# A change to a kernel

A Trainium2 kernel in raw Bass. Each change is traced through the code before it is run; then its result is given, and at the end why.

## The inputs

From the reference program:

~~~python
kernel_name = 'mk_hybrid_d2_jaxref_r8_e9b8e3'
~~~

The reference program's inputs, by name, type and shape:

~~~text
L0_attn_a_x: float32 [4, 1024, 128]
L0_attn_a_ln_gamma: float32 [128]
L0_attn_a_ln_beta: float32 [128]
L0_attn_a_W_up: float32 [128, 128]
L0_attn_a_b_up: float32 [128]
L0_attn_a_conv_w: float32 [64, 1, 3]
L0_attn_a_conv_b: float32 [64]
L0_attn_a_W_delta: float32 [64, 64]
L0_attn_a_b_delta: float32 [64]
L0_attn_a_W_B: float32 [64, 32]
L0_attn_a_W_C: float32 [64, 32]
L0_attn_a_A_log: float32 [64, 32]
L0_attn_a_D: float32 [64]
L0_attn_a_W_down: float32 [64, 128]
L0_attn_a_b_down: float32 [128]
L0_attn_b_W: float32 [128, 128]
L0_ffn_w_router: float32 [128]
L0_ffn_W_qkv: float32 [384, 128]
L0_ffn_W_out: float32 [128, 128]
L0_ffn_g1: float32 [128]
L0_ffn_g2: float32 [128]
L0_ffn_W1: float32 [341, 128]
L0_ffn_W2: float32 [341, 128]
L0_ffn_W3: float32 [128, 341]
L1_attn_a_WQ: float32 [128, 128]
L1_attn_a_WK: float32 [128, 128]
L1_attn_a_WV: float32 [128, 128]
L1_attn_a_WO: float32 [128, 128]
L1_attn_b_ln_g: float32 [128]
L1_attn_b_ln_b: float32 [128]
L1_attn_b_W_in: float32 [512, 128]
L1_attn_b_W_x: float32 [96, 256]
L1_attn_b_W_dt: float32 [256, 64]
L1_attn_b_b_dt: float32 [256]
L1_attn_b_W_out: float32 [128, 256]
L1_attn_b_conv_w: float32 [256, 1, 4]
L1_attn_b_conv_b: float32 [256]
L1_attn_b_A_log: float32 [256, 16]
L1_attn_b_D_param: float32 [256]
L1_attn_b_alpha: float32 [1]
L1_ffn_wqkv: float32 [2, 128, 1536]
L1_ffn_q_scale: float32 [2, 64]
L1_ffn_k_scale: float32 [2, 64]
L1_ffn_wo: float32 [2, 512, 128]
L1_ffn_ln_g: float32 [2, 128]
L1_ffn_ln_b: float32 [2, 128]
L1_ffn_w1: float32 [2, 128, 682]
L1_ffn_b1: float32 [2, 682]
L1_ffn_w2: float32 [2, 341, 128]
L1_ffn_b2: float32 [2, 128]
~~~

## The kernel

This version passes the check below. Parts that the changes do not touch are left out, as marked.

~~~python
from contextlib import ExitStack
import numpy as np
import concourse.bass as bass
from concourse import mybir
F32 = mybir.dt.float32
BF16 = mybir.dt.bfloat16
U32 = mybir.dt.uint32
ALU = mybir.AluOpType
ACT = mybir.ActivationFunctionType
AX_X = mybir.AxisListType.X
P = 128
D = 128
BATCH, SEQ = 4, 1024
TOK = BATCH * SEQ
TILES = TOK // P
TPB = SEQ // P
# ... lines 17 to 21 left out
        self.sem, self.base = sem, 0
    def at(self, n):
        return self.base + n
# ... lines 25 to 33 left out
def layernorm(k, second_eps=None, sp_first=None, turn=None):
# ... lines 35 to 38 left out
    stats, moments, added, rstd, shift, by_dve, by_act, taken = [k.count("ln_" + n) for n in names]
    turned = [k.count(f"ln_turned{u}") for u in range(2 * BATCH)] if turn else []
# ... lines 41 to 46 left out
    with ExitStack() as mem:
# ... lines 48 to 56 left out
        def place(u):
            return turn[0][:, (u // 2) * turn[1] + turn[2] + (u % 2) * BANK:][:, 0:BANK]
        block = mem.enter_context(nc.Block())
        @block.vector
        def _(dve):
# ... lines 62 to 88 left out
            if turn:
                for u in (4, 5):
                    dve.wait_ge(turned[u].sem, turned[u].at(1))
# ... lines 92 to 97 left out
        def _(act):
            def normal(u):
                q = u // 2
                act.wait_ge(shift.sem, shift.at(q + 1))
                for t in range(HALF * u, HALF * (u + 1)):
                    if second_eps is not None:
                        z = act.activation(k.ZZ[:, t, :], X[:, t, :], ACT.Identity, scale=RSTD2[:, t:t + 1], bias=SHIFT[:, t:t + 1])
                    else:
                        z = act.activation(Z[:, k.zindex(t), :], X[:, t, :], ACT.Identity, scale=RSTD[:, t:t + 1], bias=SHIFT[:, t:t + 1])
                z.then_inc(by_act.sem, 1)
            def take(u):
                act.wait_ge(turned[u].sem, turned[u].at(1))
# ... lines 110 to 113 left out
            elif turn:
# ... lines 115 to 124 left out
        if turn:
            @block.tensor
            def _(pe):
                for u in (0, 1, 2, 4, 5, 3, 6, 7):
# ... lines 129 to 134 left out
                    mm.then_inc(turned[u].sem, 1)
# ... lines 136 to 154 left out
    if turn:
        for t in turned:
            t.passed(1)
        taken.passed(2 * BATCH)
def scan(k, batches, halves_n, delta, du, parts, rows, stored, sel, a_col, fold, diag, u, out, gate, spare):
    nc = k.nc
    J, U = 16, 4
# ... lines 162 to 164 left out
    lane_in = [k.count(f"scan_lane_in{s}") for s in range(U)]
# ... lines 166 to 168 left out
    for s in credited:
        s.passed(U)
    runs = [(b, hf) for b in range(batches) for hf in range(halves_n)]
    with ExitStack() as mem:
# ... lines 173 to 188 left out
        def steps(eng, body, begin=None):
            for o in range(len(runs)):
                if begin:
                    begin(o)
                with eng.Fori(0, J // U - 2) as jj:
                    for s in range(U):
                        body(o, jj * U + s, s)
                for j in range(J - 2 * U, J):
                    body(o, j, j % U)
        @block.sync
        def _(sp):
            for s in credited:
                sp.sem_inc(s.sem, U)
            sp.wait_ge(*stored)
            def body(o, j, s):
                sp.wait_ge(input_up.sem, input_up.at(o * J + j - U + 1))
                for place, source in rows(runs[o][0], j):
                    sp.dma_start(b_lane[place, s % U, :], source).then_inc(lane_in[s % U].sem, 16)
# ... lines 207 to 248 left out
        def _(pool):
            def weigh_rest(o, j, s):
# ... lines 251 to 254 left out
                pool.tensor_tensor(weight[:, s % 2, MAIN:SEQ], state[s % U][:, MAIN:SEQ], c_rest[:, s % 2], ALU.mult).then_inc(
                    weighted_rest.sem, 1)
            def product(o, j, s):
                i = o * J + j
                pool.wait_ge(lane_in[s % U].sem, lane_in[s % U].at((i - s % U + U) * (16 * pieces // U)))
                pool.wait_ge(scanned.sem, scanned.at(i - 1))
                pool.tensor_tensor(inputs[:, s % 2], b_lane[:, s % U], du(*runs[o]), ALU.mult).then_inc(input_up.sem, 1)
# ... lines 262 to 269 left out
        def _(dve):
            def scan_step(o, j, s):
# ... lines 272 to 274 left out
                dve.tensor_tensor_scan(state[s % U], decay(s), inputs[:, s % 2], 0.0, ALU.mult, ALU.add).then_inc(
# ... lines 276 to 280 left out
            def body(o, j, s):
# ... lines 282 to 287 left out
                dve.tensor_tensor(weight[:, s % 2, 0:MAIN], state[s % U][:, 0:MAIN], two(2)[:, 0:MAIN], ALU.mult).then_inc(
# ... lines 289 to 296 left out
    for s in lane_in:
        s.passed(n * J // U * 16 * pieces)
def mamba_small(k):
    nc, w = k.nc, k.w
    DI, NS, KC = 64, 32, 3
    layernorm(k, second_eps=1e-5, sp_first=k.load_first)
    first_weights(k)
    A = k.arena
    FT = A[1]
    LEFT = k.arena_wide[:, 0:BATCH * (SEQ + KC - 1)].rearrange("p (b t) -> p b t", b=BATCH)
    R = A[3][0:DI].rearrange("p (b t) -> p b t", b=BATCH)
    DELTA = A[1].rearrange("p (b t) -> p b t", b=BATCH)
    U = A[0].rearrange("p (b t) -> p b t", b=BATCH)
    DU = A[2].rearrange("p (b t) -> p b t", b=BATCH)
    TMP = A[4].rearrange("p (s t) -> p s t", t=SEQ)
    PARTS = A[5].bitcast(BF16)[:, 0:BATCH * SEQ].rearrange("p (b t) -> p b t", b=BATCH)
    REST = A[5][:, 2 * SEQ:4 * SEQ].rearrange("p (s t) -> p s t", t=SEQ)
# ... lines 314 to 330 stand in the diff
    with nc.Block() as block:
        @block.sync
        def _(sp):
            sp.dma_start(selt[:, :], k.dram["c_sel1"]).then_inc(loaded.sem, 16)
            k.load_later(sp, later)
            sp.wait_ge(loaded.sem, loaded.at(16))
            for b in range(BATCH):
                sp.wait_ge(x_in.sem, x_in.at(b + 1))
                sp.dma_start(kept[b], XT[b][NPART:P, :]).then_inc(stored.sem, 16)
            sp.wait_ge(later.sem, later.at(k.later_loads))
        @block.tensor
        def _(pe):
            def free(item):
                kind, b = item
                if kind == "turn":
                    pe.wait_ge(normed.sem, normed.at(b + 1))
                elif kind == "left":
                    pe.wait_ge(left.sem, left.at(b + 2))
                elif kind == "right":
                    pe.wait_ge(right.sem, right.at(b + 1))
                elif kind == "x":
                    pe.wait_ge(x_in.sem, x_in.at(b + 1))
# ... lines 353 to 359 left out
            for n, item in enumerate(order):
                if n >= 4:
                    free(order[n - 4])
                kind, b = item
                place, normal = two(item), FT[:, b * SEQ:(b + 1) * SEQ]
                if kind == "turn":
                    for j in range(TPB):
                        mm = pe.transpose(place[:, P * j:P * (j + 1)], k.ZZ[:, b * TPB + j, :], k.ident)
                    mm.then_inc(turned.sem, 1)
                elif kind == "left":
                    pe.wait_ge(normed.sem, normed.at(b + 1))
                    product(place, w["up_left2"], normal).then_inc(left_up.sem, 1)
                elif kind == "right":
                    pe.wait_ge(normed.sem, normed.at(b + 1))
                    product(place[0:DI], w["W_up"][:, DI:2 * DI], normal).then_inc(right_up.sem, 1)
                elif kind == "x":
                    pe.wait_ge(u_up.sem, u_up.at(b + 1))
                    product(place, w["cb4"], U[0:DI, b, :]).then_inc(x_up.sem, 1)
                else:
                    pe.wait_ge(u_up.sem, u_up.at(b + 1))
                    product(place, w["delta2"], U[0:DI, b, :]).then_inc(d_up.sem, 1)
        @block.scalar
        def _(act):
            def norm(b):
                act.wait_ge(turned.sem, turned.at(b + 1))
                act.activation(FT[:, b * SEQ:(b + 1) * SEQ], two(("turn", b)), ACT.Identity, scale=w["ln_gamma"],
                               bias=w["ln_beta"]).then_inc(normed.sem, 1)
            def take_left(b):
                act.wait_ge(left_up.sem, left_up.at(b + 1))
                act.activation(LEFT[:, b, KC - 1:], two(("left", b)), ACT.Identity, bias=w["b_left2"]).then_inc(left.sem, 1)
            def gate(b):
                act.wait_ge(right_up.sem, right_up.at(b + 1))
                act.activation(R[:, b, :], two(("right", b))[0:DI], ACT.Silu, bias=w["b_right"]).then_inc(right.sem, 1)
            def channels(b):
                act.wait_ge(conv.sem, conv.at(KC * (b + 1)))
                act.activation(U[:, b, :], TMP[:, b], ACT.Silu, bias=w["conv_b2"]).then_inc(u_up.sem, 1)
            def take_x(b):
                act.wait_ge(x_up.sem, x_up.at(b + 1))
                act.wait_ge(added.sem, added.at(b + 1))
                act.activation(XT[b], two(("x", b)), ACT.Copy).then_inc(x_in.sem, 1)
            def sizes(b):
                act.wait_ge(d_up.sem, d_up.at(b + 1))
                act.activation(TMP[:, b], two(("d", b)), ACT.Abs, bias=w["b_delta2"]).then_inc(size.sem, 1)
            def decays(b):
                act.wait_ge(size.sem, size.at(b + 1))
                act.activation(TMP[:, b], TMP[:, b], ACT.Exp, scale=-1.0).then_inc(decay.sem, 1)
            act.wait_ge(left.sem, left.at(1))
            norm(0)
            norm(1)
# ... lines 409 to 436 stand in the diff
        @block.vector
        def _(dve):
            def convolve(b):
                acc = TMP[:, b]
                dve.wait_ge(left.sem, left.at(b + 2))
                dve.tensor_scalar(acc, LEFT[:, b, 0:SEQ], w["conv_w2"][:, 0:1], None, ALU.mult).then_inc(conv.sem, 1)
                for tap in range(1, KC):
                    dve.wait_ge(conv.sem, conv.at(KC * b + tap))
                    dve.scalar_tensor_tensor(out=acc, in0=LEFT[:, b, tap:tap + SEQ], scalar=w["conv_w2"][:, tap:tap + 1],
                                             in1=acc, op0=ALU.mult, op1=ALU.add).then_inc(conv.sem, 1)
            def positive(b):
                dve.wait_ge(size.sem, size.at(b + 1))
                dve.tensor_scalar(DELTA[:, b, :], two(("d", b)), w["b_delta2"], 0.0, ALU.add, ALU.max).then_inc(d_taken.sem, 1)
            def two_parts(b):
                s = b % 2
                dve.wait_ge(first.sem, first.at(b + 1))
                if b >= 2:
                    dve.wait_ge(done.sem, done.at(b - 1))
                dve.tensor_tensor(REST[0:NPART, s, :], XT[b][0:NPART], PARTS[0:NPART, b, :], ALU.subtract).then_inc(rest.sem, 1)
                dve.wait_ge(rest.sem, rest.at(b + 1))
                dve.tensor_copy(PARTS[NS:2 * NS, b, :], REST[NS:2 * NS, s, :])
                dve.tensor_copy(PARTS[2 * NS:NPART, b, :], REST[2 * NS:NPART, s, :]).then_inc(mid.sem, 1)
            def third_part(b):
                dve.wait_ge(mid.sem, mid.at(b + 1))
# ... lines 461 to 474 stand in the diff
            two_parts(2)
            positive(3)
            third_part(2)
            two_parts(3)
            third_part(3)
            for b in range(BATCH):
# ... lines 481 to 509 stand in the diff
         lambda b, j: [(slice(DI * n, DI * (n + 1)),
                        kept[b][bass.ds(j + 16 * n, 1)].rearrange("a t -> (a t)").partition_broadcast(DI)) for n in range(2)],
         (stored.sem, stored.at(16 * BATCH)),
         lambda j: selt[:, bass.ds(j * P, P)], lambda hf, j: w["A1"][:, bass.ds(j, 1)], w["fold"], lambda hf: w["D1"],
# ... lines 514 to 520 stand in the diff
    with nc.Block() as block:
        @block.tensor
        def _(pe):
            for b in range(len(batches)):
                if b >= 2:
                    pe.wait_ge(added.sem, added.at(b - 1))
                for j in range(TPB):
                    o = k.bank[2 * (b % 2) + j // 4][:, P * (j % 4):P * (j % 4 + 1)]
                    t = (b * TPB + j) * P
                    for n, (src, wt) in enumerate(zip(sources, weights)):
                        mm = pe.matmul(o, src[:, t:t + P], wt, start=n == 0, stop=n == len(sources) - 1)
                mm.then_inc(up.sem, 1)
        @block.vector
        def _(dve):
            for b, seq in enumerate(batches):
                x = k.X[:, seq * TPB:(seq + 1) * TPB, :]
                y = k.psum[:, 2 * (b % 2) * BANK:(2 * (b % 2) + 2) * BANK].rearrange("p (j d) -> p j d", d=D)
                dve.wait_ge(up.sem, up.at(b + 1))
                if scale is None:
                    dve.tensor_tensor(x, x, y, ALU.add).then_inc(added.sem, 1)
                else:
                    dve.scalar_tensor_tensor(out=x, in0=y, scalar=scale, in1=x, op0=ALU.mult,
                                             op1=ALU.add).then_inc(added.sem, 1)
    for s in (up, added):
        s.passed(len(batches))
def mamba_large(k):
    nc, w = k.nc, k.w
    HV, KC, NS = 2, 4, 16
# ... lines 549 to 551 left out
    PAIR = 2
# ... lines 553 to 560 left out
    def quad(a):
        return a.rearrange("p (h b t) -> p h b t", h=HV, b=PAIR)
    U, DELTA, DU, R = (quad(k.arena[n]) for n in (0, 1, 2, 3))
    LEFT = k.arena_wide[:, 0:HV * PAIR * (SEQ + KC - 1)].rearrange("p (h b t) -> p h b t", h=HV, b=PAIR)
    TMP = quad(k.arena[4])
    REST = k.arena6.rearrange("p (s t) -> p s t", t=SEQ)
    PARTS = k.arena[5].bitcast(BF16)[:, 0:PAIR * SEQ].rearrange("p (b t) -> p b t", b=PAIR)
    kept = nc.dram_tensor("scan_rows_large", (BATCH, NS, SEQ), F32).ap()
    stored = k.count("m7_stored")
    for pair in range(BATCH // PAIR):
        prepare(k, pair, FT, LEFT, XW, SW, U, R, DELTA, DU, TMP, REST, PARTS, HV, PAIR, GAP, NPART, NS,
                kept[pair * PAIR:(pair + 1) * PAIR], stored, loaded)
        scan(k, PAIR, HV, lambda b, hf: DELTA[:, hf, b, :], lambda b, hf: DU[:, hf, b, :],
             lambda b, c: PARTS[0:NPART, b, c * BANK:(c + 1) * BANK],
             lambda b, j: [(slice(0, P), kept[pair * PAIR + b][bass.ds(j, 1)].rearrange("a t -> (a t)").partition_broadcast(P))],
             (stored.sem, stored.at(16 * PAIR * (pair + 1))),
             lambda j: selt[:, bass.ds(j * P, P)], lambda hf, j: w["A7"][:, hf, bass.ds(j, 1)], k.ident,
             lambda hf: w["D7"][:, hf, :], lambda b, hf, c: U[:, hf, b, c * BANK:(c + 1) * BANK],
             lambda b, hf: R[:, hf, b, :], lambda b, hf: R[:, hf, b, :],
             [k.arena[5][:, n * SEQ:(n + 1) * SEQ] for n in (2, 3)])
        project_back(k, [R[:, hf].rearrange("p b t -> p (b t)") for hf in range(HV)],
                     [w["w7_outT"][:, hf, :] for hf in range(HV)], range(pair * PAIR, (pair + 1) * PAIR), w["alpha"])
    mem.close()
def prepare(k, pair, FT, LEFT, XW, SW, U, R, DELTA, DU, TMP, REST, PARTS, HV, PAIR, GAP, NPART, NS, kept, stored, loaded):
    nc, w, bank, psum = k.nc, k.w, k.bank, k.psum
    KC = 4
    names = ("resid", "turned", "normed", "weights", "cleared", "spread", "left_up", "left", "conv", "u", "right_up", "right",
             "x_up", "x_in", "d_up", "size", "decay", "log", "d_taken", "delta", "first", "rest", "mid", "parts")
    (resid, turned, normed, weights, cleared, spread, left_up, left, conv, u_up, right_up, right,
     x_up, x_in, d_up, size, decay, log, d_taken, delta_up, first, rest, mid, done) = [k.count("m7_" + n) for n in names]
    XT = REST[:, 2:2 + PAIR, :]
    order = [("turn", b) for b in range(BATCH)] if pair == 0 else []
    for b in range(PAIR):
        order += [(kind, HV * b + hf) for kind in ("left", "right") for hf in range(HV)]
    order += [("x", 0), ("d", 0), ("d", 1), ("x", 1), ("d", 2), ("d", 3)]
    def two(item):
        s = order.index(item) % 4
        return psum[:, 2 * s * BANK:(2 * s + 2) * BANK]
    with nc.Block() as block:
        @block.sync
        def _(sp):
# ... lines 602 to 606 left out
            for b in range(PAIR):
                sp.wait_ge(x_in.sem, x_in.at(b + 1))
                sp.dma_start(kept[b], XT[NPART:NPART + NS, b, :]).then_inc(stored.sem, 16)
        @block.tensor
        def _(pe):
            def free(item):
                kind, i = item
                if kind == "turn":
                    pe.wait_ge(normed.sem, normed.at(i + 1))
                elif kind == "left":
                    pe.wait_ge(left.sem, left.at(i + 2))
                elif kind == "right":
                    pe.wait_ge(right.sem, right.at(i + 1))
                elif kind == "x":
                    pe.wait_ge(x_in.sem, x_in.at(i + 1))
# ... lines 622 to 624 left out
            def turn(b, place):
                for j in range(TPB):
                    mm = pe.transpose(place[:, P * j:P * (j + 1)], k.ZZ[:, b * TPB + j, :], k.ident)
                mm.then_inc(turned.sem, 1)
            def project(b, q, place):
                if pair == 0:
                    pe.wait_ge(normed.sem, normed.at(b + 1))
                for c in range(2):
                    at = (pair * PAIR + b) * SEQ + c * BANK
                    mm = pe.matmul(place[:, c * BANK:(c + 1) * BANK], w["w7_inT"][:, q * P:(q + 1) * P], FT[:, at:at + BANK], start=True, stop=True)
                return mm
            def of_channels(b, place):
                pe.wait_ge(u_up.sem, u_up.at(HV * (b + 1)))
                if pair == 0:
                    pe.wait_ge(weights.sem, weights.at(3))
                for c in range(2):
                    for hf in range(HV):
                        mm = pe.matmul(place[:, c * BANK:(c + 1) * BANK], XW[:, hf, :], U[:, hf, b, c * BANK:(c + 1) * BANK],
                                       start=hf == 0, stop=hf == HV - 1)
                mm.then_inc(x_up.sem, 1)
            def steps(n, place):
                b, hf = n // HV, n % HV
                pe.wait_ge(x_in.sem, x_in.at(b + 1))
# ... lines 648 to 652 left out
                mm.then_inc(d_up.sem, 1)
            for n, item in enumerate(order):
                if n >= 4:
                    free(order[n - 4])
                kind, i = item
                if kind == "turn":
                    turn(i, two(item))
                elif kind == "left":
                    project(i // HV, i % HV, two(item)).then_inc(left_up.sem, 1)
                elif kind == "right":
                    project(i // HV, HV + i % HV, two(item)).then_inc(right_up.sem, 1)
# ... lines 664 to 668 left out
        def _(act):
            def sizes(b):
                for hf in range(HV):
                    n = HV * b + hf
                    act.wait_ge(d_up.sem, d_up.at(n + 1))
                    act.activation(TMP[:, hf, b, :], two(("d", n)), ACT.Abs, bias=w["b7_dt"][:, hf:hf + 1]).then_inc(size.sem, 1)
# ... lines 675 to 679 left out
            for b in range(PAIR):
                for hf in range(HV):
                    n = HV * b + hf
                    act.wait_ge(right_up.sem, right_up.at(n + 1))
                    act.activation(R[:, hf, b, :], two(("right", n)), ACT.Silu).then_inc(right.sem, 1)
                for hf in range(HV):
                    if b == PAIR - 1 and hf == HV - 1:
                        sizes(0)
                    n = HV * b + hf
                    act.wait_ge(conv.sem, conv.at(KC * (n + 1)))
                    act.activation(U[:, hf, b, :], TMP[:, hf, b, :], ACT.Silu, bias=w["conv7_b"][:, hf:hf + 1]).then_inc(u_up.sem, 1)
            for b in range(PAIR):
                if b:
                    sizes(b)
# ... lines 694 to 697 left out
                for hf in range(HV):
                    n = HV * b + hf
                    act.wait_ge(decay.sem, decay.at(n + 1))
                    act.activation(TMP[:, hf, b, :], TMP[:, hf, b, :], ACT.Ln, bias=1.0).then_inc(log.sem, 1)
        @block.vector
        def _(dve):
            dve.memset(LEFT[:, :, :, 0:KC - 1], 0.0).then_inc(left.sem, 1)
            if pair == 0:
                for b in range(BATCH):
                    dve.wait_ge(turned.sem, turned.at(b + 1))
                    dve.wait_ge(resid.sem, resid.at(b + 1))
                    dve.tensor_scalar(FT[:, b * SEQ:(b + 1) * SEQ], two(("turn", b)), w["ln7_g"], w["ln7_b"], ALU.mult, ALU.add).then_inc(normed.sem, 1)
            def take_x(b):
                dve.wait_ge(x_up.sem, x_up.at(b + 1))
                dve.tensor_copy(XT[:, b, :], two(("x", b))).then_inc(x_in.sem, 1)
            def convolve(n):
                b, hf = n // HV, n % HV
                dve.wait_ge(left_up.sem, left_up.at(n + 1))
                dve.tensor_copy(LEFT[:, hf, b, KC - 1:], two(("left", n))).then_inc(left.sem, 1)
                dve.wait_ge(left.sem, left.at(n + 2))
                acc, taps = TMP[:, hf, b, :], w["conv7_w"][:, hf, :]
                dve.tensor_scalar(acc, LEFT[:, hf, b, 0:SEQ], taps[:, 0:1], None, ALU.mult).then_inc(conv.sem, 1)
                for tap in range(1, KC):
                    dve.wait_ge(conv.sem, conv.at(KC * n + tap))
                    dve.scalar_tensor_tensor(out=acc, in0=LEFT[:, hf, b, tap:tap + SEQ], scalar=taps[:, tap:tap + 1],
                                             in1=acc, op0=ALU.mult, op1=ALU.add).then_inc(conv.sem, 1)
            for n in range(HV * PAIR - 1):
                convolve(n)
            take_x(0)
            convolve(HV * PAIR - 1)
            def positive(b):
                for hf in range(HV):
                    n = HV * b + hf
                    dve.wait_ge(size.sem, size.at(n + 1))
                    dve.tensor_scalar(DELTA[:, hf, b, :], two(("d", n)), w["b7_dt"][:, hf:hf + 1], 0.0, ALU.add, ALU.max).then_inc(d_taken.sem, 1)
            def two_parts(b):
                dve.wait_ge(first.sem, first.at(b + 1))
                dve.tensor_tensor(REST[0:NPART, b, :], XT[0:NPART, b, :], PARTS[0:NPART, b, :], ALU.subtract).then_inc(rest.sem, 1)
                dve.wait_ge(rest.sem, rest.at(b + 1))
                dve.tensor_copy(PARTS[GAP:2 * GAP, b, :], REST[GAP:2 * GAP, b, :])
                dve.tensor_copy(PARTS[2 * GAP:NPART, b, :], REST[2 * GAP:NPART, b, :]).then_inc(mid.sem, 1)
            def third_part(b):
                dve.wait_ge(mid.sem, mid.at(b + 1))
                dve.tensor_tensor(PARTS[2 * GAP:NPART, b, :], REST[2 * GAP:NPART, b, :], PARTS[2 * GAP:NPART, b, :], ALU.subtract).then_inc(done.sem, 1)
            def sum_up(b):
                for hf in range(HV):
                    n = HV * b + hf
# ... lines 745 to 752 stand in the diff
            third_part(0)
            sum_up(0)
            positive(1)
            two_parts(1)
            third_part(1)
            sum_up(1)
        @block.gpsimd
        def _(pool):
            if pair == 0:
                for b in range(BATCH):
                    pool.tensor_tensor(k.xpart(b), k.xpart(b), k.zpart(b), ALU.add).then_inc(resid.sem, 1)
                pool.memset(SW, 0.0).then_inc(cleared.sem, 1)
# ... lines 765 to 774 stand in the diff
        weights.passed(3)
        cleared.passed(1)
        spread.passed(64)
    for s in (x_up, x_in, first, rest, mid, done):
        s.passed(PAIR)
    for s in (left_up, u_up, right_up, right, d_up, size, decay, log, d_taken, delta_up):
        s.passed(HV * PAIR)
    left.passed(HV * PAIR + 1)
    conv.passed(KC * HV * PAIR)
def in_pairs(eng, n, step, reach=2):
# ... lines 785 to 790 left out
def band_attention(k):
# ... lines 792 to 795 left out
    layernorm(k, turn=(ZT, stride, WIN))
    names = ("qw", "q", "scores", "peak", "probs", "pt", "pts", "o", "inverse", "relu", "added", "cleared", "resid")
    qw, q_up, scores, peak, probs, pt, pts, o_up, inverse, relu, added, cleared, resid = [k.count("band_" + n) for n in names]
    credited = (q_up, pts, relu, added, pt, o_up, inverse)
    with ExitStack() as mem:
# ... lines 801 to 830 left out
        with nc.Block() as block:
# ... lines 832 to 871 left out
            def _(act):
# ... lines 873 to 882 left out
                def step(i, s, ahead, before):
# ... lines 884 to 886 left out
                    act.activation(PR[:, s, WIN:WIN + KEYS], bank[2 + s][:, 0:KEYS], ACT.Exp, bias=low[:, s:s + 1],
# ... lines 888 to 919 left out
            def _(pool):
                for b in range(BATCH):
                    add = pool.tensor_tensor(k.xpart(b), k.xpart(b), k.zpart(b), ALU.add)
                add.then_inc(resid.sem, 1)
def causal_attention(k):
# ... lines 925 to 948 left out
    layernorm(k, turn=(FT, SEQ, 0), sp_first=clear_first)
    inverses = nc.dram_tensor("causal_inverses", (IN, SEQ), F32).ap()
    kept = nc.dram_tensor("causal_parts", (2, BATCH, P, PARTS, SEQ), BF16).ap()
    names = ("qk_up", "first", "second", "left", "third", "v_up", "v_in", "fed", "s1_up", "s1_free", "s2_up", "probs",
             "pv", "vs_in", "o_in", "sums_out", "inverse", "sums_in", "capped", "peak", "split", "zeroed", "inv_kept", "divided", "ready", "packed")
    (qk_up, first, second, left, third, v_up, v_in, fed, s1_up, s1_free, s2_up, probs, pv, vs_in, o_in, sums_out,
# ... lines 955 to 958 left out
    with ExitStack() as mem:
# ... lines 960 to 971 left out
        def load_round(sp, r, s):
            for m in range(2):
# ... lines 974 to 976 left out
                for a in range(PARTS):
                    for c in range(PARTS):
                        rows = slice((a * PARTS + c) * HD, (a * PARTS + c + 1) * HD)
# ... lines 980 to 990 left out
        second_units, after = [], {}
# ... lines 992 to 1005 left out
        def ring_steps(out, more):
            steps = []
            if more:
                ahead = soon if more > 1 else []
                steps = scoring[LEAD:] + ahead[0:2] + [("turn", 0)] + ahead[2:]
# ... lines 1011 to 1031 left out
        with nc.Block() as block:
            @block.sync
            def _(sp):
# ... lines 1035 to 1061 left out
                def invert(r):
                    sp.wait_ge(o_in.sem, o_in.at(r + 1))
                    for hh in range(IN):
                        strip = slice(STRIP * hh, STRIP * (hh + 1))
# ... lines 1066 to 1070 left out
                    for hh in range(IN):
                        sp.dma_start(INV[STRIP * hh:STRIP * hh + HD, :], inverses[hh].partition_broadcast(HD)).then_inc(sums_in.sem, 16)
# ... lines 1073 to 1097 left out
            def _(pool):
# ... lines 1099 to 1124 left out
                def values(r):
# ... lines 1126 to 1128 left out
                    rr = slice(r, r + 1) if isinstance(r, int) else bass.ds(r, 1)
# ... lines 1130 to 1138 left out
                def body(r, s, before, more, b, g):
# ... lines 1140 to 1153 left out
                    if more:
                        turn = b + 1 + (1 if s == 0 and before else 0)
                        split_maxima(r + 1, start + steps.index(("turn", 0)), s, (peaks_in[s].sem, peaks_in[s].at(turn * 16 * PARTS)))
# ... lines 1157 to 1165 left out
            def _(pe):
                pe.wait_ge(ready.sem, ready.at(1))
                for i, (c, m) in enumerate(CH):
                    if i >= 4:
                        pe.wait_ge(left.sem, left.at(i - 3))
# ... lines 1171 to 1184 left out
                def ring_step(step, n, r, s, g):
# ... lines 1186 to 1199 left out
                    elif kind == "turn":
# ... lines 1201 to 1234 left out
                pe.wait_ge(left.sem, left.at(len(CH)))
# ... lines 1236 to 1239 left out
                for n, step in enumerate(scoring + [("turn", 0)]):
# ... lines 1241 to 1270 left out
            def _(act):
                def part_two(i):
                    c, m = CH[i]
                    act.wait_ge(left.sem, left.at(i + 1))
# ... lines 1275 to 1304 left out
            def _(dve):
                for i, (c, m) in enumerate(CH):
# ... lines 1307 to 1309 left out
                    dve.tensor_tensor(REST[:, i % 2, :], bank[i % 4], parts[c // 2 % SPACES][:, m, 0, (c % 2) * BANK:][:, 0:BANK],
                                      ALU.subtract).then_inc(left.sem, 1)
# ... lines 1312 to 1316 left out
                def ring_step(step, n, r, b, g):
# ... lines 1318 to 1330 left out
                    elif kind == "turn":
# ... lines 1332 to 1344 left out
                for n, step in enumerate(scoring + [("turn", 0)] + soon):
# ... lines 1346 to 1433 left out
def local_tables(k, sp):
# ... lines 1435 to 1440 left out
    for depth in range(2):
        for m, name in enumerate(("q_scale", "k_scale")):
            row = d["L1_ffn_" + name][depth]
            sp.dma_start(scales[depth][:, 0, m, :], row.partition_broadcast(P)).then_inc(loaded.sem, 16)
            sp.dma_start(scales[depth][:, 1, m, 0:half], row[half:HD].partition_broadcast(P)).then_inc(loaded.sem, 16)
            sp.dma_start(scales[depth][:, 1, m, half:HD], row[0:half].partition_broadcast(P)).then_inc(loaded.sem, 16)
# ... lines 1447 to 1452 left out
def local_attention(k, depth, units):
# ... lines 1454 to 1458 left out
    A = k.arena
# ... lines 1460 to 1463 left out
     probs, pt_up, pt_in, o_up, inv_in, o_in, ot_up, ot_in, y_up, added, ready2, held, tq_up) = counts = [k.count("local_" + n) for n in names]
# ... lines 1465 to 1469 left out
     probs, pt_up, pt_in, o_up, inv_in, o_in, ot_up, ot_in, y_up, added, ready2, held, tq_up) = counts = [
# ... lines 1471 to 1474 left out
    def cut(i, first, shape):
        n = int(np.prod(shape))
        flat = A[i][:, first:first + n]
# ... lines 1478 to 1504 left out
    def in_steps(eng, step, after={}):
# ... lines 1506 to 1549 left out
    def tensor(pe):
# ... lines 1551 to 1577 left out
        def masks(i, j):
            pe.wait_ge(pt_in.sem, pt_in.at(i))
            pe.sem_inc(held.sem, 1)
            for n in range(2):
                for r in range(2):
                    part = slice(64 * r, 64 * r + 64)
                    o = bank[3 + r][64 * n:64 * n + 64, :].rearrange("p (c t) -> p c t", c=PAIRS)
                    rows = MASK[part, min(j, 1), n, :].unsqueeze(1).broadcast_to([64, PAIRS, P])
                    pe.matmul(o, k.identb[part, part], rows, start=True, stop=False, skip_group_check=True)
        def scores(i, s):
# ... lines 1588 to 1590 left out
            for c in range(PAIRS):
                for n in range(2):
                    for r in range(2):
                        rows = slice(64 * r, 64 * r + 64)
# ... lines 1595 to 1623 left out
        def output(i, turned):
            pe.wait_ge(ot_in.sem, ot_in.at(i + 1))
            pe.wait_ge(added.sem, added.at(i))
            pe.wait_ge(h_in.sem, h_in.at(turned))
# ... lines 1628 to 1671 left out
    def scalar(act):
# ... lines 1673 to 1698 left out
        def exponential(i, s):
            act.wait_ge(peak.sem, peak.at(i + 1))
            act.wait_ge(pt_up.sem, pt_up.at(i - 1))
            for h in range(HEADS):
                e = act.activation(PR[:, s, h, :], two(3)[:, h * P:(h + 1) * P], ACT.Exp, bias=LOW[:, s, h:h + 1])
# ... lines 1704 to 1736 left out
    def vector(dve):
        def rotate(i, s4, part):
# ... lines 1739 to 1742 left out
            def table(a, lo, hi):
                t = TABLE[:, bass.ds(j, 1), a, :, lo:hi].rearrange("p a m d -> p (a m) d")
                return t.unsqueeze(2).broadcast_to([P, 2, HEADS, hi - lo])
# ... lines 1746 to 1766 left out
        def normal(i, s):
# ... lines 1768 to 1772 left out
            dve.tensor_tensor(OS.rearrange("p (b h) d -> p b h d", b=2), o[:, :, :, 0:HD],
                              inv.unsqueeze(3).broadcast_to([P, 2, PAIRS, HD]), ALU.mult).then_inc(o_in.sem, 1)
# ... lines 1775 to 1825 left out
    def gpsimd(pool):
        def combine(i, s4):
# ... lines 1828 to 1832 left out
            pool.tensor_tensor(heads, heads, RN[:, s4, :].unsqueeze(2).broadcast_to([P, 2 * HEADS, HD]), ALU.mult).then_inc(
# ... lines 1834 to 1840 left out
        def norm(i, s4):
            pool.wait_ge(cs_in.sem, cs_in.at(i + 1))
            pool.tensor_tensor(COS[s4], COS[s4], SIN[s4], ALU.add).then_inc(ready2.sem, 1)
            power(i, s4)
            pool.wait_ge(ready2.sem, ready2.at(i + 1))
            pool.wait_ge(rn_in.sem, rn_in.at(2 * i + 2))
            heads = COS[s4].rearrange("p (h d) -> p h d", d=HD)
            pool.tensor_tensor(heads, heads, RN[:, s4, :].unsqueeze(2).broadcast_to([P, 2 * HEADS, HD]), ALU.mult).then_inc(
                rot.sem, 1)
        def clear():
            pool.memset(A[5][:, 0:2080], 1.0).then_inc(ones_in.sem, 1)
        def start():
            power(0, 0)
            combine(0, 0)
            norm(1, 1)
        def step(i, s4, ahead, before):
            if ahead > 1:
                norm(i + 2, (s4 + 2) % RING)
# ... lines 1859 to 1863 left out
    stage.added, stage.v_in = added, v_in
# ... lines 1865 to 1886 left out
def gated_units(k, depth, attention):
# ... lines 1888 to 1894 left out
    A = k.arena
# ... lines 1896 to 1898 left out
    GL = A[3][:, 2048:3072].rearrange("p (s t) -> p s t", s=2)
    PROD = A[4][:, 0:2 * NC * BANK].rearrange("p (s c t) -> p s c t", s=2, c=NC)
# ... lines 1901 to 1907 left out
    stats, moments, rstd, hn, t_up, hnt, ag_up, gelu, prod, y_up, added, held = counts = [k.count("units_" + n) for n in names]
# ... lines 1909 to 1914 left out
    stats, moments, rstd, hn, t_up, hnt, ag_up, gelu, prod, y_up, added, held = counts = [c.part(n) for c, n in zip(counts, lengths)]
# ... lines 1916 to 1940 left out
    def tensor(pe):
        def turn(u, s):
# ... lines 1943 to 1967 left out
        def steps(after):
            for u in range(UNITS):
# ... lines 1970 to 1976 left out
                if ahead:
                    turn(u + 1, 1 - s)
# ... lines 1979 to 1988 left out
        part.turn_first, part.product_first, part.steps = lambda: turn(0, 0), lambda: product(0, 0, 0), steps
        return part
    def scalar(act):
        def affine(u, s):
            act.wait_ge(t_up.sem, t_up.at(u + 1))
            act.wait_ge(ag_up.sem, ag_up.at(NC * (u - 1)))
            act.activation(HNT[:, s, :], bank[2], ACT.Identity, scale=w["ln"][:, 0:1], bias=w["ln"][:, 1:2]).then_inc(hnt.sem, 1)
        def gate(u, s, c):
# ... lines 1997 to 2000 left out
            act.activation(GL[0:r, (s + c) % 2, :], bank[sums(s + c) + 1][0:r, :], ACT.Gelu,
                           bias=w["b1"][0:r, 1, c:c + 1]).then_inc(gelu.sem, 1)
# ... lines 2003 to 2101 left out
    stage.added = added
    return stage
def routed_ffn(k):
# ... lines 2105 to 2114 left out
    A = k.arena
    FT = A[0]
    layernorm(k, turn=(FT, SEQ, 0))
    HOTR = A[1][:, 0:T * SEQ].rearrange("p (t s) -> p t s", t=T)
    HOTT = A[1][:, T * SEQ:2 * T * SEQ].rearrange("p (t j r) -> p t j r", t=T, j=TPB)
    IOTA = A[2][:, 0:SEQ]
    SCORE = A[2][0:BATCH, SEQ:3 * SEQ].rearrange("p (s t) -> p s t", s=2)
    MASK = A[2][:, 3 * SEQ:3 * SEQ + BANK // 2].bitcast(BF16)
    QB = A[3].rearrange("p (b h q) -> p b h q", b=BATCH, h=HEADS)
    E = A[4][:, 0:BATCH * BANK].rearrange("p (b c t) -> p b c t", b=BATCH, c=TOP)
    PT = A[5][0:CAP, :].rearrange("p (b c r) -> p b c r", b=BATCH, c=HEADS // 2)
    at = [0]
# ... lines 2127 to 2151 left out
    with nc.Block() as block:
        @block.sync
        def _(sp):
            d = k.dram
            sp.dma_start(IOTA, d["c_iota"].partition_broadcast(P)).then_inc(c["loaded"].sem, 16)
# ... lines 2157 to 2160 left out
        def _(pool):
            for b in range(BATCH):
                inc(pool.tensor_tensor(k.xpart(b), k.xpart(b), k.zpart(b), ALU.add), "resid")
# ... lines 2164 to 2169 left out
        def _(pe):
# ... lines 2171 to 2241 left out
            for b in range(BATCH):
# ... lines 2243 to 2246 left out
                rows = slice(CAP * (b % PER), CAP * (b % PER + 1))
# ... lines 2248 to 2284 left out
        def _(dve):
# ... lines 2286 to 2288 left out
            for r in range(CAP // TOP):
                cur, new = SCORE[:, r % 2, :], SCORE[:, (r + 1) % 2, :]
                part = slice(r * TOP, (r + 1) * TOP)
# ... lines 2292 to 2301 left out
            for i in range(PER):
                rows = slice(i * CAP, (i + 1) * CAP)
# ... lines 2304 to 2317 left out
            for b in range(BATCH):
                inc(dve.tensor_tensor(QB[:, b], QT[:, b * CAP:(b + 1) * CAP].unsqueeze(1).broadcast_to([P, HEADS, CAP]),
                                      HEADMASK.unsqueeze(2).broadcast_to([P, HEADS, CAP]), ALU.mult), "qb")
            for b in range(BATCH):
# ... lines 2322 to 2325 left out
                inc(dve.tensor_tensor(E[:, b], s, PEAK[:, b, :].unsqueeze(2).broadcast_to([P, TOP, CAP]), ALU.subtract), "soft")
            for b in range(BATCH):
# ... lines 2328 to 2332 left out
                inc(dve.tensor_tensor(E[:, b], E[:, b], INV[:, b, :].unsqueeze(2).broadcast_to([P, TOP, CAP]), ALU.mult), "e")
# ... lines 2334 to 2367 left out
def load(k):
    nc, d, w = k.nc, k.dram, k.w
    loads = []
    def keep(name, shape, *pairs, dt=F32):
        t = k.mem.enter_context(nc.sbuf_tensor("w_" + name, list(shape), dt))
        w[name] = t[tuple(slice(None) for _ in shape)]
        for into, source in pairs:
            loads.append((w[name] if into is None else t[into], source))
        return t
    def col(ap):
        return ap.rearrange("(p a) -> p a", a=1)
    def dup(name, ap):
        keep(name, (P, 1), ((slice(0, 64),), col(ap)), ((slice(64, 128),), col(ap)))
# ... lines 2381 to 2388 left out
    keep("up_left2", (P, P), ((slice(None), slice(0, 64)), d[a + "W_up"][:, 0:64]),
         ((slice(None), slice(64, 128)), d[a + "W_up"][:, 0:64]))
# ... lines 2391 to 2393 left out
    keep("b_right", (64, 1), (None, col(d[a + "b_up"][64:128])))
    cw = d[a + "conv_w"].rearrange("d a c -> d (a c)")
    keep("conv_w2", (P, 3), ((slice(0, 64),), cw), ((slice(64, 128),), cw))
    dup("conv_b2", d[a + "conv_b"])
    dup("b_delta2", d[a + "b_delta"])
    keep("delta2", (64, P), ((slice(None), slice(0, 64)), d[a + "W_delta"]), ((slice(None), slice(64, 128)), d[a + "W_delta"]))
    keep("cb4", (64, P), *[((slice(None), slice(32 * r, 32 * r + 32)), d[a + n])
                           for r, n in enumerate(("W_C", "W_C", "W_C", "W_B"))])
    al = d[a + "A_log"].rearrange("d (n j) -> n d j", n=2)
    keep("A1", (P, 16), ((slice(0, 64),), al[0]), ((slice(64, 128),), al[1]))
# ... lines 2404 to 2411 stand in the diff
    keep_later(k, keep, loads, col)
    FIRST = BATCH + 1
    assert loads[FIRST - 1][0] is w["ident"]
    loaded = k.count("loaded")
    with nc.Block() as block:
        @block.sync
        def _(sp):
            for into, source in loads[:FIRST]:
                sp.dma_start(into, source).then_inc(loaded.sem, 16)
            sp.wait_ge(loaded.sem, loaded.at(16 * FIRST))
# ... lines 2422 to 2474 left out
def store(k):
    stored = k.count("stored")
    out = k.out.rearrange("b s d -> (b s) d").rearrange("(t p) d -> p t d", p=P)
    with k.nc.Block() as block:
        @block.sync
        def _(sp):
            for b in range(BATCH):
                part = slice(b * TPB, (b + 1) * TPB)
# ... lines 2483 to 2486 left out
def keep_later(k, keep, loads, col):
    d, w = k.dram, k.w
    k.turn = turn = []
    natural = k.arena6
    at = [0]
    def turned(source, *pairs):
# ... lines 2493 to 2496 left out
        turn.append((place, pairs or None))
        return len(turn) - 1
    def into(n, *pairs):
        turn[n] = (turn[n][0], pairs)
    full = slice(None)
    if {2, 4} & set(STAGES):
        f = "L0_ffn_"
        keep("qkvT", (P, 3 * D))
        for i, r in halves(3 * D, P):
            into(turned(d[f + "W_qkv"][i:i + r, :]), (w["qkvT"][:, i:i + r], full))
        keep("f_outT", (P, D))
        into(turned(d[f + "W_out"]), (w["f_outT"], full))
        DFF = d[f + "W1"].shape[0]
        keep("f_upT", (P, 2, DFF))
        for m, name in enumerate(("W1", "W2")):
            for i, r in halves(DFF, P):
                into(turned(d[f + name][i:i + r, :]), (w["f_upT"][:, m, i:i + r], full))
        keep("f_downT", (P, 3, D))
        for n, (i, r) in enumerate(halves(DFF, P)):
            into(turned(d[f + "W3"][:, i:i + r]), (w["f_downT"][0:r, n, :], full))
# ... lines 2517 to 2525 left out
    if 7 in STAGES:
        f = "L1_attn_b_"
        keep("w7_inT", (P, 4 * P))
        for i, r in halves(4 * P, P):
            into(turned(d[f + "W_in"][i:i + r, :]), (w["w7_inT"][:, i:i + r], full))
# ... lines 2531 to 2533 left out
        for hf in range(2):
            into(turned(d[f + "W_x"][:, hf * P:(hf + 1) * P]), (w["w7_dtin"][:, hf, :], slice(0, 64)),
                 *[(w["bc7"][:, m, hf, 32 * r:32 * r + 16], slice(64 + 16 * m, 80 + 16 * m)) for m in range(2) for r in range(3)])
            into(turned(d[f + "W_out"][:, hf * P:(hf + 1) * P]), (w["w7_outT"][:, hf, :], full))
        keep("w7_dtT", (64, 2 * P))
        for i, r in halves(2 * P, P):
            into(turned(d[f + "W_dt"][i:i + r, :]), (w["w7_dtT"][:, i:i + r], full))
        def column2(ap):
            return [((full, slice(hf, hf + 1)), col(ap[hf * P:(hf + 1) * P])) for hf in range(2)]
# ... lines 2543 to 2550 left out
        keep("alpha", (P, 1), (None, d[f + "alpha"].partition_broadcast(P)))
# ... lines 2552 to 2560 left out
def turn_weights(k):
    nc, w = k.nc, k.w
    up, out, clear = k.count("turn_up"), k.count("turn_out"), k.count("turn_clear")
    if not k.turn:
        return
    with nc.Block() as block:
        @block.tensor
        def _(pe):
            for n, (place, _) in enumerate(k.turn):
# ... lines 2570 to 2574 left out
        def _(dve):
# ... lines 2576 to 2587 left out
            for n, (place, pairs) in enumerate(k.turn):
# ... lines 2589 to 2598 left out
def more_constants_attention(c, bf16):
# ... lines 2600 to 2628 left out
    c["c_ranks"] = bf16(np.broadcast_to(np.where(rank >= np.arange(64)[None, None], 0.0, MASKED), (P, 8, 64)).reshape(P, 512))
    c["c_heads"] = (np.arange(P)[:, None] // 8 == np.arange(16)[None]).astype(f32)
def build(nc, dram, out):
# ... lines 2632 to 2634 left out
    with ExitStack() as mem:
# ... lines 2636 to 2667 left out
        k.zpart = lambda b: k.Zpad[:, b * (TPB + 1) + 1:(b + 1) * (TPB + 1), :]
        k.xpart = lambda b: k.X[:, b * TPB:(b + 1) * TPB, :]
        big = mem.enter_context(nc.sbuf_tensor("arena", [P, 6 * TOK + 16], F32))
        k.big = big
        k.arena = [big[:, (i * TOK + (16 if i > 2 else 0)):][:, 0:TOK] for i in range(6)]
# ... lines 2673 to 2717 left out
~~~

## The check

Each version is built for the chip and then run in the instruction-level simulator with its race detector on. The run must end, and the outputs must be finite and agree with the reference within bounds. A version can fail by a data race, a semaphore race, a deadlock, NaN or inf, wrong values, a read of memory that it has not written, or a refusal by the build. The simulator fills memory that was never written with NaN and refuses most reads of bytes that still belong to an earlier tile.

## Change 1, to the kernel above

~~~diff
--- before.py
+++ after.py
@@ -314,17 +314,17 @@
     XT = [k.zpart(b).rearrange("p j d -> p (j d)") for b in range(BATCH)]
     NPART = 3 * NS
     psum = k.psum
-    names = ("bias", "added", "turned", "normed", "left_up", "left", "conv", "u", "right_up", "right", "x_up", "x_in", "d_up",
+    names = ("added", "turned", "normed", "left_up", "left", "conv", "u", "right_up", "right", "x_up", "x_in", "d_up",
              "size", "d_taken", "first", "rest", "mid", "parts", "decay", "log", "delta", "stored")
-    (bias_in, added, turned, normed, left_up, left, conv, u_up, right_up, right, x_up, x_in, d_up,
+    (added, turned, normed, left_up, left, conv, u_up, right_up, right, x_up, x_in, d_up,
      size, d_taken, first, rest, mid, done, decay, log, delta_up, stored) = [k.count("m1_" + n) for n in names]
     kept = nc.dram_tensor("scan_rows_small", (BATCH, NS, SEQ), F32).ap()
     mem = ExitStack()
     selt = mem.enter_context(nc.sbuf_tensor("m1_sel", [NPART, 16 * P], BF16))
     loaded, later = k.count("m1_sel_in"), k.count("later")
-    order = [("turn", 0), ("turn", 1), ("left", 0), ("turn", 2), ("left", 1), ("right", 0), ("x", 0), ("d", 0),
-             ("left", 2), ("turn", 3), ("right", 1), ("x", 1), ("d", 1), ("left", 3), ("right", 2), ("x", 2), ("d", 2),
-             ("right", 3), ("x", 3), ("d", 3)]
+    order = [("turn", 0), ("turn", 1), ("left", 0), ("turn", 2), ("left", 1), ("turn", 3), ("left", 2), ("x", 0), ("left", 3),
+             ("right", 0), ("d", 0), ("x", 1), ("right", 1), ("d", 1), ("right", 2), ("x", 2), ("d", 2), ("right", 3),
+             ("x", 3), ("d", 3)]
     def two(item):
         s = order.index(item) % 4
         return psum[:, 2 * s * BANK:(2 * s + 2) * BANK]
@@ -409,28 +409,29 @@
             take_left(0)
             norm(2)
             take_left(1)
+            norm(3)
+            channels(0)
+            take_left(2)
+            channels(1)
+            take_x(0)
+            take_left(3)
             gate(0)
-            channels(0)
-            take_x(0)
-            take_left(2)
-            norm(3)
-            channels(1)
+            channels(2)
             sizes(0)
+            take_x(1)
             gate(1)
-            take_x(1)
-            take_left(3)
             sizes(1)
             gate(2)
-            channels(2)
+            channels(3)
             take_x(2)
             sizes(2)
             gate(3)
-            channels(3)
+            decays(0)
+            decays(1)
             take_x(3)
-            for b in range(BATCH - 1):
-                decays(b)
-            sizes(BATCH - 1)
-            decays(BATCH - 1)
+            decays(2)
+            sizes(3)
+            decays(3)
             for b in range(BATCH):
                 act.wait_ge(decay.sem, decay.at(b + 1))
                 act.activation(TMP[:, b], TMP[:, b], ACT.Ln, bias=1.0).then_inc(log.sem, 1)
@@ -461,14 +462,15 @@
                 dve.tensor_tensor(PARTS[2 * NS:NPART, b, :], REST[2 * NS:NPART, b % 2, :], PARTS[2 * NS:NPART, b, :],
                                   ALU.subtract).then_inc(done.sem, 1)
             dve.memset(LEFT[:, :, 0:KC - 1], 0.0).then_inc(left.sem, 1)
+            dve.memset(A[3][DI:DI + 1, :], 1.0)
             convolve(0)
             convolve(1)
+            convolve(2)
             positive(0)
-            convolve(2)
+            convolve(3)
             two_parts(0)
             positive(1)
             third_part(0)
-            convolve(3)
             two_parts(1)
             positive(2)
             third_part(1)
@@ -481,29 +483,15 @@
                 dve.wait_ge(d_taken.sem, d_taken.at(b + 1))
                 dve.wait_ge(log.sem, log.at(b + 1))
                 dve.tensor_tensor(DELTA[:, b, :], DELTA[:, b, :], TMP[:, b], ALU.add).then_inc(delta_up.sem, 1)
-            dve.wait_ge(delta_up.sem, delta_up.at(BATCH))
-            dve.tensor_tensor(DU[:, BATCH - 1, :], DELTA[:, BATCH - 1, :], U[:, BATCH - 1, :], ALU.mult)
+                dve.wait_ge(delta_up.sem, delta_up.at(b + 1))
+                dve.tensor_tensor(DU[:, b, :], DELTA[:, b, :], U[:, b, :], ALU.mult)
         @block.gpsimd
         def _(pool):
-            bias = w["b_down_row"].unsqueeze(1).broadcast_to([P, TPB, D])
-            def residual(b):
-                pool.tensor_tensor(k.zpart(b), k.zpart(b), bias, ALU.add).then_inc(bias_in.sem, 1)
-                pool.wait_ge(bias_in.sem, bias_in.at(b + 1))
+            for b in range(BATCH):
                 pool.tensor_tensor(k.xpart(b), k.xpart(b), k.zpart(b), ALU.add).then_inc(added.sem, 1)
-            def first_part(b):
+            for b in range(BATCH):
                 pool.wait_ge(x_in.sem, x_in.at(b + 1))
                 pool.tensor_copy(PARTS[0:NPART, b, :], XT[b][0:NPART]).then_inc(first.sem, 1)
-            residual(0)
-            residual(1)
-            residual(2)
-            first_part(0)
-            residual(3)
-            for b in range(1, BATCH):
-                first_part(b)
-            pool.wait_ge(conv.sem, conv.at(KC * BATCH))
-            for b in range(BATCH - 1):
-                pool.wait_ge(delta_up.sem, delta_up.at(b + 1))
-                pool.tensor_tensor(DU[:, b, :], DELTA[:, b, :], U[:, b, :], ALU.mult)
     later_weights(k)
     scan(k, BATCH, 1, lambda b, hf: DELTA[:, b, :], lambda b, hf: DU[:, b, :],
          lambda b, c: PARTS[0:NPART, b, c * BANK:(c + 1) * BANK],
@@ -514,7 +502,7 @@
          lambda b, hf, c: U[:, b, c * BANK:(c + 1) * BANK], lambda b, hf: R[:, b, :], lambda b, hf: R[:, b, :],
          [k.zpart(b).rearrange("p j d -> p (j d)") for b in range(2)])
     mem.close()
-    project_back(k, [R.rearrange("p b t -> p (b t)")], [w["W_down"]])
+    project_back(k, [A[3][0:DI + 1]], [w["W_down_b"]])
 def project_back(k, sources, weights, batches=range(BATCH), scale=None):
     nc = k.nc
     up, added = k.count("back_up"), k.count("back_added")
@@ -745,8 +733,9 @@
                     dve.wait_ge(d_taken.sem, d_taken.at(n + 1))
                     dve.wait_ge(log.sem, log.at(n + 1))
                     dve.tensor_tensor(DELTA[:, hf, b, :], DELTA[:, hf, b, :], TMP[:, hf, b, :], ALU.add).then_inc(delta_up.sem, 1)
-                dve.wait_ge(delta_up.sem, delta_up.at(HV * (b + 1)))
-                dve.tensor_tensor(DU[:, 1, b, :], DELTA[:, 1, b, :], U[:, 1, b, :], ALU.mult)
+                for hf in range(HV):
+                    dve.wait_ge(delta_up.sem, delta_up.at(HV * b + hf + 1))
+                    dve.tensor_tensor(DU[:, hf, b, :], DELTA[:, hf, b, :], U[:, hf, b, :], ALU.mult)
             positive(0)
             two_parts(0)
             take_x(1)
@@ -765,10 +754,6 @@
             for b in range(PAIR):
                 pool.wait_ge(x_in.sem, x_in.at(b + 1))
                 pool.tensor_copy(PARTS[0:NPART, b, :], XT[0:NPART, b, :]).then_inc(first.sem, 1)
-            pool.wait_ge(conv.sem, conv.at(KC * HV * PAIR))
-            for b in range(PAIR):
-                pool.wait_ge(delta_up.sem, delta_up.at(HV * b + 1))
-                pool.tensor_tensor(DU[:, 0, b, :], DELTA[:, 0, b, :], U[:, 0, b, :], ALU.mult)
     if pair == 0:
         for s in (resid, turned, normed):
             s.passed(BATCH)
@@ -2404,8 +2389,7 @@
     keep("D1col", (64, 1), (None, col(d[a + "D"])))
     keep("D1", (P, 64))
     keep("fold", (P, 64), (None, d["c_fold"]))
-    keep("W_down", (64, P), (None, d[a + "W_down"]))
-    keep("b_down_row", (P, P), (None, d[a + "b_down"].partition_broadcast(P)))
+    keep("W_down_b", (65, P), (slice(0, 64), d[a + "W_down"]), (slice(64, 65), d[a + "b_down"].rearrange("(a d) -> a d", a=1)))
     keep("minus_half", (P, TILES))
     k.minus_half = w["minus_half"]
     LATER = len(loads)
~~~

### Trace

1. The hunks in order.
 - mamba_small names: `bias_in` is dropped and `order` is rewritten (20 items over 4 PSUM slots of two banks).
 - ACT: calls reordered, with `decays` and `take_x` moved.
 - DVE: new `dve.memset(A[3][DI:DI + 1, :], 1.0)`; `convolve(2)` and `convolve(3)` move earlier; all four DU products are here now.
 - Pool: bias add and DU products removed, with their waits on `bias_in`, `conv` and `delta_up`.
 - project_back call: source becomes `A[3][0:DI + 1]`, weight becomes `W_down_b`.
 - mamba_large: DU half 0 moves from Pool to DVE; Pool loses its `conv` and `delta_up` waits.
 - load: `W_down` and `b_down_row` become `W_down_b` (65 x 128).

2. Order, by index: 0 turn0, 1 turn1, 2 left0, 3 turn2, 4 left1, 5 turn3, 6 left2, 7 x0, 8 left3, 9 right0, 10 d0, 11 x1, 12 right1, 13 d1, 14 right2, 15 x2, 16 d2, 17 right3, 18 x3, 19 d3. It holds 4 each of turn, left, right, x and d. `two` uses index mod 4 and PE calls `free(order[n - 4])`, so every slot reuse waits for that slot's previous consumer. The branch for "d" is in the part left out (353-359); it does not depend on position.

3. Does PE against ACT deadlock? First trips: norm(0), norm(1) take turned 1, 2. take_left(0) needs item 2, which needs normed 1. norm(2) needs item 3. take_left(1) needs item 4: free(turn0) is normed 1, and its own wait is normed 2. norm(3) needs item 5: normed 2. channels(0) needs conv 3, which DVE reaches once left is 2. take_left(2) needs item 6: left 2, normed 3. channels(1) needs conv 6, left 3. take_x(0) needs item 7: normed 3, u_up 1. take_left(3) needs item 8: left 3, normed 4. All are already issued by then.

4. Middle trips: gate(0) needs item 9 (normed 4). channels(2) needs conv 9; convolve(2) is third on DVE and needs left 4, from take_left(2). sizes(0) needs item 10 (left 4, u_up 1). take_x(1) needs item 11 (x_in 1, u_up 2). gate(1) needs item 12 (left 5). sizes(1) needs item 13 (right 1). gate(2) needs item 14, after d0 is consumed: sizes(0) gives size 1, and `positive(0)`, which follows convolve(2), needs only size 1. channels(3) needs conv 12; convolve(3) follows positive(0) and has left 5.

5. Last trips: take_x(2) needs item 15 (x_in 2, u_up 3). sizes(2) needs item 16 (right 2). gate(3) needs item 17, after d1: size 2, and positive(1) on DVE after two_parts(0). That needs first 1, which Pool gives after x_in 1. take_x(3) needs item 18 (x_in 3, u_up 4). sizes(3) needs item 19 (right 3). decays(0..3) need size 1..4, each set earlier in ACT's list. DVE's positive(3) follows two_parts(2), which needs first 3 from x_in 3 and done 1; neither needs positive(3). two_parts(3) needs done 2, given by third_part(2) just before it. No cycle appears.

6. DELTA and FT are both A[1]. Could positive(b) overwrite FT[b] while right b still reads it? The pairs on PE are right0 at 9 and d0 at 10, 12 and 13, 14 and 16, 17 and 19; left b is earlier still. positive(b) waits for size b+1, whose ACT instruction waited for d_up b+1. The Trainium skill's TensorE page states that MATMULs start and complete in program order, so the reads have ended.

7. TMP: convolve(b) writes TMP[b], channels(b) reads it after conv, sizes(b) overwrites it later on ACT and waits d_up b+1, which needs u_up b+1 and hence channels(b) complete. decays(b) waits size b+1; the Ln waits decay b+1. The interleaving of x3 between decays does not touch TMP.

8. PSUM reads of d by two engines: ACT's `sizes` reads first, and `positive` reads after `dve.wait_ge(size.sem, size.at(b + 1))`. They do not overlap.

9. DU is A[2]; the former conv wait on Pool suggests it overlays LEFT. Do the moved DU writes meet a read of LEFT? LEFT's readers are the convolves. DU[0] waits for log 1; all Ln follow channels(3) on ACT, which waited for conv 12. So every convolve has finished before log 1, and that closes the removed conv wait. U[b] is covered because size b+1 required d_up, hence u_up b+1. DELTA[b] is covered by the added `dve.wait_ge(delta_up.sem, delta_up.at(b + 1))`.

10. Pool: `added` now counts one plain X + Z per batch, and take_x(b) still waits for added b+1 before writing XT over zpart(b). The bias add was in place on Z; apart from the add into X, nothing printed read Z with the bias afterwards, before XT's overwrite. The separate first_part loop waits x_in b+1, which ACT produces without waiting on `first` for batches 0 and 1. Step 5 covers later ones.

11. Ones row: the memset writes partition 64 of A[3], 4096 columns, a start on a quadrant boundary. R is `A[3][0:DI]`, partitions 0 to 63, so gate and the scan's `out` write other partitions. It has no increment; project_back reads it in a later Block, after the scan. A[3] starts 16 columns late and LEFT takes 4104 columns, 8 past A[2], so if `arena_wide` starts at A[2], LEFT ends before A[3].

12. Does anything else live in A[3] row 64 during this block? k.ZZ is read by turns 0 to 3 while the memset runs, and its placement is among the lines left out. If ZZ lay in A[3], row 64 would be ones and the pair unordered. No printed line places it there; this stays an open risk. The unseen bodies of `first_weights` and `later_weights` are likewise undecided.

13. The product: `A[3][0:65]` gives src[:, t:t+128] with K = 65, and wt is 65 x 128; both start at partition 0. The single source has start and stop both true. Output is y·W_down + 1·b_down, and X has had x + z added, so the sum equals the earlier one. `scale` is None, so the bias is unscaled, as before.

14. `W_down_b`: `keep` applies `t[into]` with a bare slice, and both destinations are [64, 128] and [1, 128]. `b_down` viewed as (1, 128) matches. Two loads replace two loads, so counts stand, and both precede `LATER = len(loads)`. Per-partition space shrinks by 512 bytes. A left-out reader of the old names cannot be excluded.

15. mamba_large: sum_up's first loop increments delta_up for hf 0, 1 to HV·b + 2; the added waits ask HV·b + 1 and + 2. DU[hf, b] may overlay LEFT; sum_up(0) follows convolve(3) on DVE and is behind log, whose ACT stream waited for every conv in its channels. No Pool wait was needed by anything else printed.

16. No printed line yields a fault. The riskiest new access is the ones row; R's `A[3][0:DI]` keeps the gate off it, and the Block boundary orders it before project_back. The remaining doubt is the hidden placement of ZZ, where a conflict would show first as a race. The forecast is a pass.

Verdict before the run: it passes the check (chance of passing: 80 in 100).

### Result

The version passed the check.

## Why change 1 passed

A near version failed with a data race:

~~~text
RaceCondition: Single-core race (core 0)
WRITE(arena) without proper synchronization with prior op READ(arena) which is PE instruction #45, but this WRITE is only synchronized with PE instructions through #44.
Prior Instruction I-470 :  PE Matmult wait:S[m1_normed]>=1 out=[dt.float32@psum_set+2048:[[4096, 64], [1, 512]]] in=[dt.float32@arena_set+4096:[[24592, 128], [1, 512]], dt.float32@w_W_up_set+64:[[128, 128], [1, 64]]] start_tensor_calc=True stop_tensor_calc=True tile_size=(128, 64) tile_position=(0, 0) 
[cut]
~~~

From that version to this one:

~~~diff
--- before.py
+++ after.py
@@ -324,5 +324,5 @@
     loaded, later = k.count("m1_sel_in"), k.count("later")
     order = [("turn", 0), ("turn", 1), ("left", 0), ("turn", 2), ("left", 1), ("turn", 3), ("left", 2), ("x", 0), ("left", 3),
-             ("d", 0), ("right", 0), ("x", 1), ("d", 1), ("right", 1), ("right", 2), ("x", 2), ("d", 2), ("right", 3),
+             ("right", 0), ("d", 0), ("x", 1), ("right", 1), ("d", 1), ("right", 2), ("x", 2), ("d", 2), ("right", 3),
              ("x", 3), ("d", 3)]
     def two(item):
@@ -416,10 +416,10 @@
             take_x(0)
             take_left(3)
-            sizes(0)
             gate(0)
             channels(2)
+            sizes(0)
             take_x(1)
+            gate(1)
             sizes(1)
-            gate(1)
             gate(2)
             channels(3)
~~~

The place where it could most easily have broken is `A[1]`, which is both `FT` and `DELTA`. The right products read `FT` through `normal`; `positive(b)` overwrites the same columns of `DELTA`. The only wait in `positive(b)` is `dve.wait_ge(size.sem, size.at(b + 1))`, and `sizes(b)` waits for `d_up`. So that chain covers a right product if PE issues it before the d product of the same batch, or if ACT has already waited for its `right_up` in `gate(b)`.

The new `order` does so: `("right", 0)` is item 9 and `("d", 0)` item 10; for batches 1 to 3 the pairs are 12 and 13, 14 and 16, 17 and 19. ACT's new list also puts every `gate(b)` before `sizes(b)`. The TensorE page of the Trainium skill says MATMULs start and complete in program order.

The near version put d first, at 9 and 10 and at 12 and 13, and `sizes(b)` before `gate(b)` for batches 0 and 1. Its message names a PE read at `arena_set+4096`, the start of `A[1]`, by a matmul with `w_W_up_set+64`, writing `psum_set+2048`: slot 2, item 10, `("right", 0)`. The write is synchronized only through #44, likely the last matmul of `("d", 0)`. The writer is cut; it is likely `positive(0)`. The rule, from code and message: a wait on an engine's product covers only what that engine issued, or itself waited for, before it.

On a chip. No chip run of this version is shown, and a pass in the simulator leaves that open.

The trace in hindsight. The forecast was right. Step 6 decided it: it asked about this very overlap and closed it with the positions and PE's program order.

Step 5 is false in three places. "item 18 (x_in 3, u_up 4)": `free(order[14])` is `("right", 2)`, so right 3 and u_up 4. "item 19 (right 3)": `free(order[15])` is `("x", 2)`, so x_in 3, with u_up 4. "done 2, given by third_part(2)": `third_part(1)` brings done to 2. No cycle follows from the right values.

The pass settles for the checker the doubt of step 12 about `ZZ` and that of step 14 about readers of the old names. The "d" branch of `free` and the start of `arena_wide` were left out, so steps 2, 4, 5 and 11 partly rested on unseen lines.

To carry over. When a product order on PE is rearranged and a buffer is reused in place, check that every matmul reading the old contents is issued before the one whose semaphore releases the overwriting engine, or is waited for on the way.
